# Finer interleaving of feature transposes, first feed-forward tiles, z tiles and layer-norm statistics on the PE and Pool engines

A Trainium2 kernel in raw Bass, reviewed for correctness before it was run.

## The reference

~~~python
import numpy as np
import jax
import jax.numpy as jnp
def _softmax(x, axis=-1):
    return jax.nn.softmax(x, axis=axis)
def _gelu(x):
    return jax.nn.gelu(x, approximate=True)
def _silu(x):
    return jax.nn.silu(x)
def _sigmoid(x):
    return jax.nn.sigmoid(x)
def _layernorm(x, axis=-1, eps=1e-5):
    m = jnp.mean(x, axis=axis, keepdims=True)
    v = jnp.var(x, axis=axis, keepdims=True)
    return (x - m) / jnp.sqrt(v + eps)
def _scatter_add(tgt, idx, src, axis=0):
    return tgt.at[idx].add(src)
def _segment_sum(src, seg, n):
    return jax.ops.segment_sum(src, seg, n)
kernel_name = 'mk_conv_seq_d2_conv_nchw1024_07f928'
def setup_inputs(seed: int = 0):
    np.random.seed(seed)
    _w = jnp.asarray
    def _rec_inputs():
        import jax
        import jax.numpy as jnp
        _gk = jax.random.key(seed)
        x = -0.0005207 + 1.001 * jax.random.normal(jax.random.fold_in(_gk, 1), (2, 1024, 32, 32), jnp.float32)
        return x
    x = _rec_inputs()
    def _L0_conv_setup():
        import jax, jax.numpy as jnp
        import numpy as np
        DIM = 32
        ED = DIM * DIM
        HID = ED * 4
        EPS = 1e-05
        def _ln(x, g, b):
            m = x.mean(axis=(-2, -1), keepdims=True)
            v = jnp.var(x, axis=(-2, -1), keepdims=True)
            return (x - m) * jax.lax.rsqrt(v + EPS) * g + b
        key = jax.random.key(seed)
        ks = jax.random.split(key, 10)
        b, s, d = (2, 1024, DIM)
        inp = {'x': jax.random.normal(ks[0], (b, s, d, d), dtype=jnp.float32), 'log_A': jax.random.normal(ks[1], (d,), dtype=jnp.float32) * 0.02, 'w_dt': jax.random.normal(ks[2], (d,), dtype=jnp.float32) / np.sqrt(d), 'b_dt': jnp.zeros((), dtype=jnp.float32), 'g_ssm': jnp.ones((d, d), dtype=jnp.float32), 'b_ssm': jnp.zeros((d, d), dtype=jnp.float32), 'g_ffn': jnp.ones((d, d), dtype=jnp.float32), 'b_ffn': jnp.zeros((d, d), dtype=jnp.float32), 'W1': jax.random.normal(ks[3], (ED, HID), dtype=jnp.float32) / np.sqrt(ED), 'bb1': jnp.zeros((HID,), dtype=jnp.float32), 'W2': jax.random.normal(ks[4], (HID, ED), dtype=jnp.float32) / np.sqrt(HID), 'bb2': jnp.zeros((ED,), dtype=jnp.float32)}
        return inp
    _L0_conv_all = _L0_conv_setup()
    _L0_conv_in = {k: v for k, v in _L0_conv_all.items() if k in ('log_A', 'w_dt', 'b_dt', 'g_ssm', 'b_ssm', 'g_ffn', 'b_ffn', 'W1', 'bb1', 'W2', 'bb2', )}
    del _L0_conv_all
    def _L1_conv_setup():
        import jax, jax.numpy as jnp
        import numpy as np
        import math
        B, CIN, CP, H, W = (16, 1024, 512, 32, 32)
        ORDER = 2
        GAMMA = 0.0001
        EPS = 1e-05
        def _rbf_kernel(t, p, g):
            b, c, h, w = t.shape
            n = c * h * w
            tf = t.reshape(b, n)
            pf = p.reshape(b, n)
            gf = g.reshape(b, n)
            beta = math.exp(-2.0 * GAMMA)
            alphas = [math.sqrt((2.0 * GAMMA) ** o / math.factorial(o) * beta) for o in range(ORDER + 1)]
            t_taylor = jnp.stack([jnp.float32(a) * tf ** o for o, a in enumerate(alphas)], axis=1)
            p_taylor = jnp.stack([jnp.float32(a) * pf ** o for o, a in enumerate(alphas)], axis=1)
            att = jnp.einsum('bkn,bn->bk', p_taylor, gf)
            out = jnp.einsum('bk,bkn->bn', att, t_taylor)
            return out.reshape(b, c, h, w)
        key = jax.random.key(seed)
        k = jax.random.split(key, 5)
        x = jax.random.normal(k[0], (B, CIN, H, W), dtype=jnp.float32)
        s_in = 1.0 / math.sqrt(CIN)
        s_p = 1.0 / math.sqrt(CP)
        Wt = jax.random.normal(k[1], (CP, CIN), dtype=jnp.float32) * s_in
        Wp = jax.random.normal(k[2], (CP, CIN), dtype=jnp.float32) * s_in
        Wg = jax.random.normal(k[3], (CP, CIN), dtype=jnp.float32) * s_in
        Wz = jax.random.normal(k[4], (CIN, CP), dtype=jnp.float32) * s_p
        gn_w = jnp.ones((CIN,), dtype=jnp.float32)
        gn_b = jnp.zeros((CIN,), dtype=jnp.float32)
        return {'x': x, 'Wt': Wt, 'Wp': Wp, 'Wg': Wg, 'Wz': Wz, 'gn_w': gn_w, 'gn_b': gn_b}
    _L1_conv_all = _L1_conv_setup()
    _L1_conv_in = {k: v for k, v in _L1_conv_all.items() if k in ('Wt', 'Wp', 'Wg', 'Wz', 'gn_w', 'gn_b', )}
    del _L1_conv_all
    return {
        "x": x,
        "L0_conv_log_A": _L0_conv_in["log_A"],
        "L0_conv_w_dt": _L0_conv_in["w_dt"],
        "L0_conv_b_dt": _L0_conv_in["b_dt"],
        "L0_conv_g_ssm": _L0_conv_in["g_ssm"],
        "L0_conv_b_ssm": _L0_conv_in["b_ssm"],
        "L0_conv_g_ffn": _L0_conv_in["g_ffn"],
        "L0_conv_b_ffn": _L0_conv_in["b_ffn"],
        "L0_conv_W1": _L0_conv_in["W1"],
        "L0_conv_bb1": _L0_conv_in["bb1"],
        "L0_conv_W2": _L0_conv_in["W2"],
        "L0_conv_bb2": _L0_conv_in["bb2"],
        "L1_conv_Wt": _L1_conv_in["Wt"],
        "L1_conv_Wp": _L1_conv_in["Wp"],
        "L1_conv_Wg": _L1_conv_in["Wg"],
        "L1_conv_Wz": _L1_conv_in["Wz"],
        "L1_conv_gn_w": _L1_conv_in["gn_w"],
        "L1_conv_gn_b": _L1_conv_in["gn_b"],
    }
def reference(x, L0_conv_log_A, L0_conv_w_dt, L0_conv_b_dt, L0_conv_g_ssm, L0_conv_b_ssm, L0_conv_g_ffn, L0_conv_b_ffn, L0_conv_W1, L0_conv_bb1, L0_conv_W2, L0_conv_bb2, L1_conv_Wt, L1_conv_Wp, L1_conv_Wg, L1_conv_Wz, L1_conv_gn_w, L1_conv_gn_b):
    import jax
    import jax.numpy as jnp
    def _L0_conv_ref(x, log_A, w_dt, b_dt, g_ssm, b_ssm, g_ffn, b_ffn, W1, bb1, W2, bb2):
        import jax, jax.numpy as jnp
        import numpy as np
        DIM = 32
        ED = DIM * DIM
        HID = ED * 4
        EPS = 1e-05
        def _ln(x, g, b):
            m = x.mean(axis=(-2, -1), keepdims=True)
            v = jnp.var(x, axis=(-2, -1), keepdims=True)
            return (x - m) * jax.lax.rsqrt(v + EPS) * g + b
        b, s, d, _ = x.shape
        xn = _ln(x, g_ssm, b_ssm)
        A_cont = -jnp.exp(log_A)
        dt = jax.nn.softplus(jnp.einsum('bsrc,c->bsr', xn, w_dt) + b_dt)
        log_a = dt * A_cont
        cs = jnp.cumsum(log_a, axis=1)
        log_M = cs[:, :, None, :] - cs[:, None, :, :]
        tmask = jnp.arange(s)[:, None] >= jnp.arange(s)[None, :]
        M = jnp.where(tmask[None, :, :, None], jnp.exp(log_M), 0.0)
        ssm_out = jnp.einsum('btjr,bjrc->btrc', M, xn) + x
        fn = _ln(ssm_out, g_ffn, b_ffn).reshape(b, s, d * d)
        h = jax.nn.gelu(fn @ W1 + bb1, approximate=False)
        y = (h @ W2 + bb2).reshape(b, s, d, d)
        return ssm_out + y
    def _L1_conv_ref(x, Wt, Wp, Wg, Wz, gn_w, gn_b):
        import jax, jax.numpy as jnp
        import numpy as np
        import math
        B, CIN, CP, H, W = (16, 1024, 512, 32, 32)
        ORDER = 2
        GAMMA = 0.0001
        EPS = 1e-05
        def _rbf_kernel(t, p, g):
            b, c, h, w = t.shape
            n = c * h * w
            tf = t.reshape(b, n)
            pf = p.reshape(b, n)
            gf = g.reshape(b, n)
            beta = math.exp(-2.0 * GAMMA)
            alphas = [math.sqrt((2.0 * GAMMA) ** o / math.factorial(o) * beta) for o in range(ORDER + 1)]
            t_taylor = jnp.stack([jnp.float32(a) * tf ** o for o, a in enumerate(alphas)], axis=1)
            p_taylor = jnp.stack([jnp.float32(a) * pf ** o for o, a in enumerate(alphas)], axis=1)
            att = jnp.einsum('bkn,bn->bk', p_taylor, gf)
            out = jnp.einsum('bk,bkn->bn', att, t_taylor)
            return out.reshape(b, c, h, w)
        t = jnp.einsum('oc,bchw->bohw', Wt, x)
        p = jnp.einsum('oc,bchw->bohw', Wp, x)
        g = jnp.einsum('oc,bchw->bohw', Wg, x)
        y = _rbf_kernel(t, p, g)
        z = jnp.einsum('oc,bchw->bohw', Wz, y)
        mu = jnp.mean(z, axis=(1, 2, 3), keepdims=True)
        var = jnp.mean((z - mu) ** 2, axis=(1, 2, 3), keepdims=True)
        zn = (z - mu) * jax.lax.rsqrt(var + EPS)
        zn = zn * gn_w[None, :, None, None] + gn_b[None, :, None, None]
        return zn + x
    def _gn(v, G=32, eps=1e-5):
        B_, C_, H_, W_ = v.shape
        g = v.reshape(B_, G, C_ // G, H_, W_)
        m = jnp.mean(g, axis=(2, 3, 4), keepdims=True)
        s = jnp.var(g, axis=(2, 3, 4), keepdims=True)
        return ((g - m) / jnp.sqrt(s + eps)).reshape(v.shape)
    def _ln_c(v, eps=1e-6):
        m = jnp.mean(v, axis=1, keepdims=True)
        s = jnp.var(v, axis=1, keepdims=True)
        return (v - m) / jnp.sqrt(s + eps)
    def _ln_t(v, eps=1e-5):
        m = jnp.mean(v, axis=-1, keepdims=True)
        s = jnp.var(v, axis=-1, keepdims=True)
        return (v - m) / jnp.sqrt(s + eps)
    def _to_tokens(v):
        B_, C_, H_, W_ = v.shape
        return v.reshape(B_, C_, H_ * W_).transpose(0, 2, 1)
    def _from_tokens(t, like):
        B_, C_, H_, W_ = like.shape
        return t.transpose(0, 2, 1).reshape(B_, C_, H_, W_)
    x = _L0_conv_ref(x, L0_conv_log_A, L0_conv_w_dt, L0_conv_b_dt, L0_conv_g_ssm, L0_conv_b_ssm, L0_conv_g_ffn, L0_conv_b_ffn, L0_conv_W1, L0_conv_bb1, L0_conv_W2, L0_conv_bb2)
    x = _L1_conv_ref(x, L1_conv_Wt, L1_conv_Wp, L1_conv_Wg, L1_conv_Wz, L1_conv_gn_w, L1_conv_gn_b)
    return x
_drawn_inputs = setup_inputs
def setup_inputs(seed=0):
    import zlib
    import numpy as np
    out = dict(_drawn_inputs(seed))
    spreads = {'L0_conv_g_ssm': (1.0, 0.2),
     'L0_conv_b_ssm': (0.0, 0.1),
     'L0_conv_g_ffn': (1.0, 0.2),
     'L0_conv_b_ffn': (0.0, 0.3),
     'L0_conv_bb1': (0.0, 0.305),
     'L0_conv_bb2': (0.0, 0.1),
     'L1_conv_gn_w': (1.0, 0.2),
     'L1_conv_gn_b': (0.0, 0.1)}
    factors = {'L0_conv_log_A': 8.0, 'L1_conv_Wt': 8.0, 'L1_conv_Wp': 8.0, 'L1_conv_Wg': 8.0}
    for name, (base, spread) in spreads.items():
        noise = np.random.default_rng([zlib.crc32(name.encode()), seed]).standard_normal(out[name].shape)
        drawn = base * np.exp(spread * noise) if base else spread * noise
        out[name] = jnp.asarray(drawn.astype(out[name].dtype))
    for name, factor in factors.items():
        out[name] = (out[name] * factor).astype(out[name].dtype)
    return out
~~~

## The kernel before

This version passed the check below.

Parts that the change does not touch are left out, as marked.

~~~python
import math
import concourse.bass as bass
from concourse import mybir
F32 = mybir.dt.float32
F32R = mybir.dt.float32r
ACT = mybir.ActivationFunctionType
ALU = mybir.AluOpType
AX_X = mybir.AxisListType.X
P = 128
HALF = 512
B, S, ED, HID, CP = 2, 1024, 1024, 4096, 512
D = 32
ST, KT = S // P, ED // P
JB = 4
ROUNDS = HID // P // JB
OT = CP // P
RPT = P // D
LN_EPS = 1e-5
GAMMA = 1e-4
ALPHA2 = [(2.0 * GAMMA) ** k / math.factorial(k) * math.exp(-2.0 * GAMMA) for k in range(3)]
W1_SLABS = HID // P
SLABS = 2 * W1_SLABS + 4 * OT
TILES_FF = 2 * W1_SLABS
TILES_GP = TILES_FF + 4 * OT
TILES_T = TILES_GP + 2 * OT
TILES = TILES_T + 2 * ST
ROWS_Y = 1 + ST * ROUNDS
TR_AT = 1
BC_AT = 10
BACK_AT = BC_AT + KT // 2
BACKS = 2 * (2 * ST - BACK_AT)
CONST_DMAS = 1 + 2 * RPT
ACT_NORM = ST // 2
NORMS = 2 * ST - ACT_NORM
X_ACT = ST // 2
C_GS, C_BS, C_GF, C_BF, C_B1, C_GN, C_BN = 0, 8, 16, 24, 32, 64, 72
COLS = 80
def build(nc, x, slabs, w2, cols, bb2, w_dt, log_a, b_dt, consts, spread, out):
    K = 1024
# ... lines 40 to 94 left out
    A = nc.alloc_psum_tensor("A", [P, 4, HALF], F32)
    C = nc.alloc_psum_tensor("C", [P, 4, HALF], F32)
# ... lines 97 to 101 left out
    for n in ("const_in", "slab_in0", "slab_in1", "out_done", "ones_ready", "drow_ready", "negA_ready", "dtw_ready",
              "stats", "rows_ready", "ve_ready", "rstd_ready", "norm_ready", "tr_done", "xnT_ready", "dt_done", "xr_in", "spread_in", "tables_in", "bb2_in", "fn_lo", "nmr_ready", "norm_act", "x_norm_act", "xnT_dve", "decay_zero", "decay_hi_ready", "spread_ready", "fn_hi",
              "abs_ready", "relu_ready", "exp_ready", "log_ready", "sp_ready", "decay_ready", "bc_done", "scanned",
              "back_done", "radd_done", "bb2_added", "fn_tr_done", "fn_parts", "fn_split",
              "w_hi_ready", "w_ready", "tileA", "gelu_parts", "hid_split", "tileC", "yadded",
              "x1_hi", "x1_split", "g_ready", "pg_ready", "p_used", "s3_ready", "tot_done", "coef_ready",
              "t_lin", "t_used", "y_parts", "y_split", "z_ready", "z_stats", "zmv_ready", "mu_done", "mu_ready",
              "zw_ready", "var_done", "zve_ready", "zrstd_ready", "zscale_ready", "zbias_ready", "zn_ready",
              "add_dve", "add_pool", "dve_c", "alpha_ready", "b1_ready"):
        sem[n] = nc.alloc_semaphore(n)
    x_in = [nc.alloc_semaphore(f"x_in{i}") for i in range(ST)]
# ... lines 113 to 116 left out
    def load_slab(sp, b, pos, slot, src):
        if not (isinstance(pos, int) and pos + SLABS * b < 2):
            sp.wait_ge(sem["w_ready"], pos + SLABS * b - 1)
        sp.dma_start(raw[:, slot, :], src).then_inc(slab_in[slot], 16)
    with nc.Block() as block:
        def adds(b):
            on_pool = [c for c in range(ST) if c % 2 or (b + 1 < B and c == ST - 2)]
            return on_pool, [c for c in range(ST) if c not in on_pool]
        def adds_before(b, who):
            return sum(len(adds(i)[who]) for i in range(b))
        def added(b, c):
            who = 0 if c in adds(b)[0] else 1
            return ("add_pool", "add_dve")[who], adds_before(b, who) + adds(b)[who].index(c) + 1
        def xnT(b, h):
            if b:
                return "xnT_ready", 2 * KT * b - KT // 2 + h + 1
            if h < KT:
                return "xnT_ready", h + 1
            return ("xnT_dve", (h - KT) // 2 + 1) if h % 2 else ("xnT_ready", KT + (h - KT) // 2 + 1)
        @block.sync
        def _(sp):
# ... lines 138 to 151 left out
            for b in range(B):
# ... lines 153 to 162 left out
                for m in range(W1_SLABS + 2, W1_SLABS + 4 * OT):
                    load_slab(sp, b, m + W1_SLABS, m % 2, slabs[m])
                    x0 = 2 * (m - W1_SLABS - 3)
                    if b + 1 < B and 0 <= x0 < ST:
                        if x0 == 0:
                            sp.wait_ge(sem["tileC"], ROWS_Y * (b + 1))
# ... lines 169 to 180 left out
        def fn_cut(i):
            return (slice(None), i % KT, slice(i // KT * HALF, (i // KT + 1) * HALF))
        def fn_bank(i):
            if i < KT:
                return C[:, i % 4, :]
            i = (i - KT) % 6
            return A[:, 2 * i + 1, :] if i < 2 else C[:, i - 2, :]
        @block.gpsimd
        def _(pool):
# ... lines 190 to 192 left out
                pool.wait_ge(sem["w_hi_ready"], SLABS * b + pos + 1)
                nc.gpsimd.tensor_tensor(lo, raw[:, slot, :], hi.bitcast(F32), ALU.subtract).then_inc(sem["w_ready"], 1)
            def low1(b, pos, ring):
                low(b, pos, pos_slot(pos), w1_hi[:, ring, :], w1_lo[:, ring, :])
            def pos_slot(pos):
                return pos % 2
            def inv_std(n, tiles, negative_mean=False, together=1):
                for st in tiles[::together]:
                    c = slice(st, st + together)
                    pool.wait_ge(sem["stats"], n + st + together)
                    nc.gpsimd.tensor_scalar(ve[:, c], mv[:, c, 1], LN_EPS, None, ALU.add).then_inc(sem["ve_ready"], together)
                    pool.wait_ge(sem["ve_ready"], n + st + together)
                    nc.gpsimd.tensor_tensor(rstd[:, c], ve[:, c], mhalf[:, 0:together], ALU.pow)\
                        .then_inc(sem["rstd_ready"], together)
                    if negative_mean and st < ACT_NORM:
                        pool.wait_ge(sem["rstd_ready"], n + st + together)
                        for t in range(st, st + together):
                            nc.gpsimd.tensor_scalar(nmr[:, t:t + 1], mv[:, t, 0:1], rstd[:, t:t + 1], -1.0, ALU.mult, ALU.mult)\
                                .then_inc(sem["nmr_ready"], 1)
            def z_inv_std(b):
                pool.wait_ge(sem["zve_ready"], b + 1)
                nc.gpsimd.tensor_tensor(zw[:, 3:4], zw[:, 2:3], mhalf[:, 0:1], ALU.pow).then_inc(sem["zrstd_ready"], 1)
            def z_adds(b, tiles):
                for c in tiles:
                    pool.wait_ge(sem["zn_ready"], ST * b + c + 1)
                    nc.gpsimd.tensor_tensor(zsb[:, c, :], zsb[:, c, :], acc[b][:, c, :], ALU.add)\
                        .then_inc(sem["add_pool"], 1)
            def clear_decay():
                for part_of in (decay_hi, decay_lo):
                    nc.gpsimd.memset(part_of[:].bitcast(F32), 0.0).then_inc(sem["decay_zero"], 1)
            clear_decay()
            pool.wait_ge(sem["ones_ready"], 2)
            inv_std(0, range(ST), negative_mean=True)
            low1(0, 0, 0)
            low1(0, 1, 1)
            for b in range(B):
                n0 = 2 * ST * b + ST
                if b == 0:
                    inv_std(n0, range(ST), negative_mean=True)
                else:
                    on_pool = adds(b - 1)[0]
                    z_inv_std(b - 1)
                    z_adds(b - 1, on_pool[:2])
                    inv_std(n0, range(ST // 2), negative_mean=True, together=4)
                    z_adds(b - 1, on_pool[2:3])
                    inv_std(n0, range(ST // 2, ST), together=4)
                    z_adds(b - 1, on_pool[3:])
                for i in range(1, 2 * KT, 2):
                    cut = fn_cut(i)
                    pool.wait_ge(sem["fn_hi"], 2 * KT * b + i + 1)
                    nc.gpsimd.tensor_tensor(act_lo[cut], part[:, i % 4, :], act_hi[b][cut].bitcast(F32), ALU.subtract)\
                        .then_inc(sem["fn_lo"], 1)
                with pool.Fori(0, ROUNDS) as g:
                    low(b, 8 * g + 2, 0, w2_hi[:, 0, :], w2_lo[:, 0, :])
                    low(b, 8 * g + 3, 1, w2_hi[:, 1, :], w2_lo[:, 1, :])
                    low(b, 8 * g + 4, 0, w1_hi[:, 0, :], w1_lo[:, 0, :])
                    low(b, 8 * g + 5, 1, w2_hi[:, 2, :], w2_lo[:, 2, :])
                    low(b, 8 * g + 6, 0, w1_hi[:, 1, :], w1_lo[:, 1, :])
                    low(b, 8 * g + 7, 1, w2_hi[:, 3, :], w2_lo[:, 3, :])
                    low(b, 8 * g + 8, 0, w1_hi[:, 0, :], w1_lo[:, 0, :])
                    low(b, 8 * g + 9, 1, w1_hi[:, 1, :], w1_lo[:, 1, :])
                for m in range(W1_SLABS + 2, W1_SLABS + 4 * OT):
                    if b + 1 < B and W1_SLABS + 3 * OT <= m < W1_SLABS + 3 * OT + 2:
                        h = (m - W1_SLABS - 3 * OT) * ST // 2
                        inv_std(2 * ST * (b + 1), range(h, h + ST // 2))
                    if b + 1 < B and m == W1_SLABS + 4 * OT - 2:
                        pool.wait_ge(sem["y_split"], 2 * OT * (b + 1))
                        clear_decay()
                    low1(b, m + W1_SLABS, m % 2)
                if b + 1 < B:
                    low1(b + 1, 0, 0)
                    low1(b + 1, 1, 1)
            z_inv_std(B - 1)
            z_adds(B - 1, adds(B - 1)[0])
        @block.scalar
        def _(act):
            def high(b, pos, loads, slot, dst, free):
                act.wait_ge(slab_in[slot], 16 * loads)
                if free:
                    act.wait_ge(sem[free[0]], free[1])
                nc.scalar.activation(dst, raw[:, slot, :], ACT.Copy).then_inc(sem["w_hi_ready"], 1)
            def high1(b, m):
                pos = m if m < 2 else m + W1_SLABS
                last = m - 2 if m >= 2 else m + W1_SLABS + 4 * OT - 2
                done = 2 * (last + 1) if last < W1_SLABS + 3 * OT else TILES_T + 4 * (last - W1_SLABS - 3 * OT + 1)
                done += TILES * (b if m >= 2 else b - 1)
                high(b, pos, SLABS // 2 * b + pos // 2 + 1, pos % 2, w1_hi[:, m % 2, :], ("tileA", done) if done > 0 else None)
            def transposed(b, h):
                k, n = h % KT, h // KT
# ... lines 282 to 323 left out
            for b in range(B):
# ... lines 325 to 330 left out
                for i in range(2 * KT):
                    k = i % KT
                    act.wait_ge(sem["fn_tr_done"], 2 * KT * b + i + 1)
                    if i >= 4:
                        act.wait_ge(sem["fn_lo" if i % 2 else "fn_split"], KT * b + (i - 4) // 2 + 1)
                    nc.scalar.activation(part[:, i % 4, :], fn_bank(i), ACT.Identity, bias=col[:, C_BF + k:C_BF + k + 1],
                                         scale=col[:, C_GF + k:C_GF + k + 1]).then_inc(sem["fn_parts"], 1)
                if b:
                    act.wait_ge(sem["out_done"], 16 * ST * b)
                act.wait_ge(sem["fn_split"], KT * (b + 1))
                act.wait_ge(sem["fn_lo"], KT * (b + 1))
                def gelus(g, j):
                    for n in range(2):
                        i = 2 * j + n
                        u = TILES_FF * b + 8 * g + i
                        act.wait_ge(sem["tileA"], TILES * b + 8 * g + (3 if isinstance(g, int) and i == 1 else i + 1))
                        if not isinstance(u, int) or u >= 4:
                            act.wait_ge(sem["hid_split"], u - 3)
                        nc.scalar.activation(part[:, i % 4, :], A[:, i % 4, :], ACT.Gelu, bias=b1g[:, j:j + 1])
                        nc.scalar.activation(hid_hi[:, j, n * HALF:(n + 1) * HALF], A[:, i % 4, :], ACT.Gelu,
                                             bias=b1g[:, j:j + 1]).then_inc(sem["gelu_parts"], 1)
                def ff_round(g):
                    n0 = SLABS // 2 * b + 4 * g + 2
                    u0 = TILES * b + 8 * g
                    last = ("tileC", ROWS_Y * b + ST * g + 1)
                    high(b, 8 * g + 2, n0, 0, w2_hi[:, 0, :], last)
                    high(b, 8 * g + 3, n0, 1, w2_hi[:, 1, :], None)
                    act.wait_ge(sem["b1_ready"], ROUNDS * b + g + 1)
                    gelus(g, 0)
                    high(b, 8 * g + 4, n0 + 1, 0, w1_hi[:, 0, :], ("tileA", u0 + (3 if isinstance(g, int) else 2)))
                    high(b, 8 * g + 5, n0 + 1, 1, w2_hi[:, 2, :], None)
                    gelus(g, 1)
                    high(b, 8 * g + 6, n0 + 2, 0, w1_hi[:, 1, :], ("tileA", u0 + 4))
                    high(b, 8 * g + 7, n0 + 2, 1, w2_hi[:, 3, :], None)
                    gelus(g, 2)
                    gelus(g, 3)
                    high(b, 8 * g + 8, n0 + 3, 0, w1_hi[:, 0, :], ("tileA", u0 + 6))
                    high(b, 8 * g + 9, n0 + 3, 1, w1_hi[:, 1, :], ("tileA", u0 + 8))
                ff_round(0)
                with act.Fori(1, ROUNDS) as g:
# ... lines 371 to 382 left out
                for i in range(2 * OT):
                    act.wait_ge(sem["t_used"], 2 * OT * b + i + 1)
                    nc.scalar.activation(part[:, i % 4, :], part[:, i % 4, :], ACT.Identity, bias=coef[:, 0:1])\
                        .then_inc(sem["y_parts"], 1)
# ... lines 387 to 391 left out
                for i in range(2 * ST):
                    act.wait_ge(sem["tileA"], TILES * b + TILES_T + i + 1)
                    if b + 1 < B and i % 2 == 0:
                        act.wait_ge(sem["norm_ready"], NORMS * (b + 1) - X_ACT + i // 2 + 1)
                    nc.scalar.activation(zsb[:, i // 2, (i % 2) * HALF:(i % 2 + 1) * HALF], A[:, i % 4, :], ACT.Copy)\
                        .then_inc(sem["z_ready"], 1)
                    if b + 1 < B and TR_AT <= i < TR_AT + KT:
                        transposed(b + 1, 2 * (i - TR_AT))
                        transposed(b + 1, 2 * (i - TR_AT) + 1)
                    if b + 1 < B and i == TR_AT + KT - 1:
                        decays(b + 1)
                    if i % 4 == 3 and i < 8:
                        high1(b, W1_SLABS + 3 * OT + 2 + i // 4)
                    elif i == 11 and b + 1 < B:
                        high1(b + 1, 0)
                if b + 1 < B:
# ... lines 408 to 410 left out
        def _(dve):
# ... lines 412 to 426 left out
            def minus_abs(b):
                dve.wait_ge(sem["dt_done"], b + 1)
                V = C[:, 3, 0:S // 4]
# ... lines 430 to 448 left out
            for st in range(ST):
# ... lines 450 to 452 left out
                if st == ST - 2:
                    dve.wait_ge(sem["tables_in"], 32)
                    dve.wait_ge(sem["const_in"], 16 * CONST_DMAS)
                    nc.vector.tensor_scalar(dtw[:], mask, wcol[:, 0:1], None, ALU.mult).then_inc(sem["dtw_ready"], 1)
            tile_mv(0, ST - 1)
            for st in range(ST - 2, ST):
# ... lines 459 to 480 left out
            def scan(b, k):
                dve.wait_ge(sem["bc_done"], KT * b + k + 1)
                nc.vector.tensor_tensor_scan(hs[:, k, :], flat(pair(C if b else A, k)), hs[:, k, :], 0.0, ALU.mult, ALU.add)\
                    .then_inc(sem["scanned"], 1)
            def residual(b, k):
# ... lines 486 to 491 left out
            for b in range(B):
                n0 = 2 * ST * b
                if b == 0:
                    for k in range(KT + 1):
                        if k < KT:
                            scan(0, k)
                        if k:
                            residual(0, k - 1)
                else:
                    for k in range(BACKS + 2, KT):
                        residual(b, k)
                dve.wait_ge(sem["radd_done"], KT * (b + 1))
                def ln_stats(st):
                    tile_stats(n0 + ST, st, acc[b])
                    if st:
                        tile_mv(n0 + ST, st - 1)
                def fn_part(i):
                    if i < 2 * KT:
                        if b and i < KT:
                            name, v = added(b - 1, i)
                            dve.wait_ge(sem[name], v)
                        dve.wait_ge(sem["fn_parts"], 2 * KT * b + i + 1)
                        nc.vector.tensor_copy(act_hi[b][fn_cut(i)], part[:, i % 4, :]).then_inc(sem["fn_hi"], 1)
                    if i % 2:
                        h = i - 1
                        split_part(h, "fn_hi", 2 * KT * b + h + 1, (act_lo[fn_cut(h)], act_hi[b][fn_cut(h)]))\
                            .then_inc(sem["fn_split"], 1)
                for st in range(ST):
                    ln_stats(st)
                tile_mv(n0 + ST, ST - 1)
                if b:
                    for c in adds(b - 1)[1]:
                        z_add(b - 1, c)
                for i in range(2 * KT):
                    fn_part(i)
                    if i < ST - ACT_NORM:
                        normalise(n0 + ST, ACT_NORM + i, acc[b], xn)
                dve.wait_ge(sem["norm_act"], ACT_NORM * (b + 1))
                def hid_parts(g):
                    for i in range(2 * JB):
                        cut = (slice(None), i // 2, slice((i % 2) * HALF, (i % 2 + 1) * HALF))
                        split_part(i, "gelu_parts", TILES_FF * b + 8 * g + i + 1, (hid_lo[cut], hid_hi[cut]))\
                            .then_inc(sem["hid_split"], 1)
                def round_bias(g):
                    nc.vector.tensor_scalar(b1g[:, 0:JB], col[:, bass.ds(C_B1 + JB * g, JB)], 0.0, None, ALU.add)\
                        .then_inc(sem["b1_ready"], 1)
                round_bias(0)
# ... lines 539 to 581 left out
                for i in range(2 * OT + 1):
                    if i < 2 * OT:
# ... lines 584 to 589 left out
                        nc.vector.tensor_tensor(part[:, i % 4, :], A[:, i % 4, :], part[:, i % 4, :], ALU.mult)\
                            .then_inc(sem["t_used"], 1)
                    if i:
                        h = i - 1
                        cut = (slice(None), h // 2, slice((h % 2) * HALF, (h % 2 + 1) * HALF))
                        split_part(h, "y_parts", 2 * (2 * OT * b + i), (hid_lo[cut], hid_hi[cut])).then_inc(sem["y_split"], 1)
                    if b + 1 < B and i < ST:
                        x_stats(b + 1, i)
                if b + 1 < B:
# ... lines 599 to 610 left out
                                normalise(n1, st, x_land[b + 1], xe)
                        elif i == TR_AT + KT - 1:
                            minus_abs(b + 1)
                            softplus(b + 1)
                            decay_split(b + 1)
                        elif i >= BACK_AT:
                            residual(b + 1, 2 * (i - BACK_AT))
                            residual(b + 1, 2 * (i - BACK_AT) + 1)
                        elif i >= BC_AT:
                            scan(b + 1, 2 * (i - BC_AT))
                            scan(b + 1, 2 * (i - BC_AT) + 1)
                dve.wait_ge(sem["z_stats"], 2 * ST * (b + 1))
                nc.vector.bn_aggr(zmv[:, 0:2], zst[:].rearrange("p a c -> p (a c)")).then_inc(sem["zmv_ready"], 1)
                dve.wait_ge(sem["zmv_ready"], b + 1)
                if b + 1 < B:
                    residual(b + 1, BACKS)
                dve.wait_ge(sem["mu_done"], b + 1)
                link(nc.vector.tensor_scalar(zmv[:, 2:3], A[:, 3, 0:1], 1.0 / P, None, ALU.mult))
                link(nc.vector.tensor_tensor(zmv[:, 3:4], zmv[:, 0:1], zmv[:, 2:3], ALU.subtract))
                link(nc.vector.tensor_tensor(zmv[:, 4:5], zmv[:, 3:4], zmv[:, 3:4], ALU.mult))
                nc.vector.tensor_tensor(zw[:, 0:1], zmv[:, 4:5], zmv[:, 1:2], ALU.add).then_inc(sem["zw_ready"], 1)
                if b + 1 < B:
                    residual(b + 1, BACKS + 1)
                dve.wait_ge(sem["var_done"], b + 1)
                nc.vector.tensor_scalar(zw[:, 2:3], A[:, 3, 8:9], 1.0 / P, LN_EPS, ALU.mult, ALU.add)\
                    .then_inc(sem["zve_ready"], 1)
                dve.wait_ge(sem["zrstd_ready"], b + 1)
                nc.vector.tensor_scalar(zscale[:], col[:, C_GN:C_GN + ST], zw[:, 3:4], None, ALU.mult)\
                    .then_inc(sem["zscale_ready"], 1)
                dve.wait_ge(sem["zscale_ready"], b + 1)
                link(nc.vector.tensor_scalar(zbias[:], zscale[:], zmv[:, 2:3], -1.0, ALU.mult, ALU.mult))
                nc.vector.tensor_tensor(zbias[:], zbias[:], col[:, C_BN:C_BN + ST], ALU.add).then_inc(sem["zbias_ready"], 1)
            for c in adds(B - 1)[1]:
                z_add(B - 1, c)
        @block.tensor
        def _(pe):
            def three(dst, hi, lo, rhs_hi, rhs_lo, first, last):
                nc.tensor.matmul(dst, hi, rhs_hi, start=first, stop=False)
                nc.tensor.matmul(dst, hi, rhs_lo, start=False, stop=False)
                return nc.tensor.matmul(dst, lo, rhs_hi, start=False, stop=last)
            def slab_tile(bank, ring, n, off=0, kn=KT, width=P, before=None):
                for k in range(kn):
                    if before:
                        before(k)
                    c = slice(k * width + off, k * width + off + P)
                    r = slice(n * HALF, (n + 1) * HALF)
                    last = three(A[:, bank, :], w1_hi[:, ring, c], w1_lo[:, ring, c], act_hi[b][:, k, r], act_lo[:, k, r],
                                 k == 0, k == kn - 1)
                return last.then_inc(sem["tileA"], 1)
            pe.wait_ge(sem["tables_in"], 32)
            pe.wait_ge(sem["ones_ready"], 2)
            def transpose_x(b, h):
                k, n = h % KT, h // KT
                if k == 0 and b == 0 and n == 0:
                    pe.wait_ge(sem["x_norm_act"], X_ACT)
                elif k == 0:
                    pe.wait_ge(sem["norm_ready"], NORMS * b - X_ACT + ST // 2 * (n + 1))
                if h >= 3:
                    name, v = xnT(b, h - 3)
                    pe.wait_ge(sem[name], v)
                for q in range(ST // 2):
                    i = nc.tensor.transpose(C[:, h % 3, q * P:(q + 1) * P],
                                            xe[:, n * ST // 2 + q, k * P:(k + 1) * P], ident)
                i.then_inc(sem["tr_done"], 1)
            def rows_dt(b, h):
                k, n = h % KT, h // KT
                name, v = xnT(b, h)
                pe.wait_ge(sem[name], v)
                for j in (2 * n, 2 * n + 1):
                    i = nc.tensor.matmul(C[j * D:(j + 1) * D, 3, 0:S // 4], dtw[:, k, :],
                                         hs[:, k, j * S // 4:(j + 1) * S // 4], start=k == 0, stop=k == KT - 1)
                if h == 2 * KT - 1:
                    i.then_inc(sem["dt_done"], 1)
            for h in range(2 * KT):
                transpose_x(0, h)
                if h == 2:
                    pe.wait_ge(sem["dtw_ready"], 1)
                if h >= 2:
                    rows_dt(0, h - 2)
            rows_dt(0, 2 * KT - 2)
            rows_dt(0, 2 * KT - 1)
            pe.wait_ge(sem["spread_ready"], 1)
            def spread_decay(b, k):
                if k >= 2:
                    pe.wait_ge(sem["scanned"], KT * b + k - 1)
                for n in range(2):
                    for low, decay in enumerate((decay_hi, decay_lo)):
                        i = nc.tensor.matmul(pair(C if b else A, k)[:, n, :], spread_s[:, k, :],
                                             decay[:, n * HALF:(n + 1) * HALF], start=not low, stop=low == 1)
                i.then_inc(sem["bc_done"], 1)
            def scan_back(b, k):
                pe.wait_ge(sem["scanned"], KT * b + k + 1)
                if k >= 2:
                    pe.wait_ge(sem["radd_done"], KT * b + k - 1)
                dst = flat(pair(C, k))
                for st in range(ST):
                    i = nc.tensor.transpose(dst[:, st * P:(st + 1) * P], hs[:, k, st * P:(st + 1) * P], ident)
                i.then_inc(sem["back_done"], 1)
            pe.wait_ge(sem["decay_ready"], 4)
            for k in range(KT + 1):
                if k < KT:
                    spread_decay(0, k)
                if k:
                    scan_back(0, k - 1)
            for b in range(B):
                if b:
                    for k in range(BACKS + 2, KT):
                        scan_back(b, k)
                def transpose_fn(i):
                    n, k = i // KT, i % KT
                    if k == 0 and n == 0:
                        pe.wait_ge(sem["norm_act"], ACT_NORM * (b + 1))
                    elif k == 0:
                        pe.wait_ge(sem["norm_ready"], NORMS * (b + 1) - X_ACT)
                    if 4 <= i < KT:
                        pe.wait_ge(sem["fn_parts"], 2 * KT * b + i - 3)
                    elif i >= KT + 2:
                        pe.wait_ge(sem["fn_parts"], 2 * KT * b + i - 5)
                    for q in range(ST // 2):
                        ins = nc.tensor.transpose(fn_bank(i)[:, q * P:(q + 1) * P],
                                                  xn[:, n * ST // 2 + q, k * P:(k + 1) * P], ident)
                        if i == 0 and q == 0:
                            ins.then_inc(sem["tileC"], 1)
                    ins.then_inc(sem["fn_tr_done"], 1)
                pe.wait_ge(sem["radd_done"], KT * (b + 1))
                for i in range(KT):
                    transpose_fn(i)
                def ff_round(g):
                    for i in (0, 2, 1, 3, 4, 5, 6, 7) if isinstance(g, int) else range(2 * JB):
                        j, n = i // 2, i % 2
                        if n == 0:
                            pe.wait_ge(sem["w_ready"], SLABS * b + slab_pos(g, j) + 1)
                        if not isinstance(g, int) or i >= 4:
                            pe.wait_ge(sem["gelu_parts"], TILES_FF * b + 8 * g + i - 3)
                        if isinstance(g, int) and i == 1:
                            pe.wait_ge(sem["fn_split"], KT * (b + 1))
                            pe.wait_ge(sem["fn_lo"], KT * (b + 1))
                        slab_tile(i % 4, j % 2, n, before=feature_tile if isinstance(g, int) and i == 0 else None)
                    for st in range(ST):
                        v = ST * ROUNDS * b + ST * g + st
                        if not isinstance(v, int) or v >= 2:
                            pe.wait_ge(sem["yadded"], v - 1)
                        for j in range(JB):
                            if st == 0:
                                pe.wait_ge(sem["w_ready"], SLABS * b + 8 * g + W2_POS[j] + 1)
                                pe.wait_ge(sem["hid_split"], TILES_FF * b + 8 * g + 2 * j + 2)
                            s = slice(st * P, (st + 1) * P)
                            for n in range(2):
                                r = slice(n * HALF, (n + 1) * HALF)
                                ins = three(pair(C, st)[:, n, :], hid_hi[:, j, s], hid_lo[:, j, s], w2_hi[:, j, r],
                                            w2_lo[:, j, r], j == 0, j == JB - 1)
                        ins.then_inc(sem["tileC"], 1)
                def feature_tile(k):
                    transpose_fn(KT + k)
                    pe.wait_ge(sem["fn_lo" if k % 2 else "fn_split"], KT * b + k // 2 + 1)
                ff_round(0)
                with pe.Fori(1, ROUNDS) as g:
                    ff_round(g)
                def gp_tiles(o):
                    for w in range(2):
                        pe.wait_ge(sem["w_ready"], SLABS * b + 2 * W1_SLABS + 2 * o + w + 1)
                        if isinstance(o, int):
                            pe.wait_ge(sem["gelu_parts"], TILES_FF * (b + 1))
                        elif w == 0:
                            pe.wait_ge(sem["g_ready"], 2 * OT * b + 2 * o)
                        else:
                            pe.wait_ge(sem["p_used"], OT * b + o)
                        for n in range(2):
                            for k in range(KT):
                                if isinstance(o, int) and w == 0 and n == 0:
                                    pe.wait_ge(sem["x1_split"], ST * b + k + 1)
                                c = slice(k * P, (k + 1) * P)
                                r = slice(n * HALF, (n + 1) * HALF)
                                ins = three(A[:, 2 * w + n, :], w1_hi[:, w, c], w1_lo[:, w, c], act_hi[b][:, k, r],
                                            act_lo[:, k, r], k == 0, k == KT - 1)
                            ins.then_inc(sem["tileA"], 1)
                gp_tiles(0)
                with pe.Fori(1, OT) as o:
                    gp_tiles(o)
                def t_tile(o, i):
                    if i % 2 == 0:
                        pe.wait_ge(sem["w_ready"], SLABS * b + 2 * W1_SLABS + 2 * OT + o + 1)
                    slab_tile(i % 4, (i // 2) % 2, i % 2)
                pe.wait_ge(sem["g_ready"], 2 * OT * (b + 1))
                for i in range(2):
                    t_tile(0, i)
                pe.wait_ge(sem["s3_ready"], b + 1)
                nc.tensor.matmul(C[:, 0, 0:3], ones[:], s3[:, 0:3], start=True, stop=True).then_inc(sem["tot_done"], 1)
                pe.wait_ge(sem["p_used"], OT * (b + 1))
                for i in range(2, 2 * OT):
                    if i >= 4:
                        pe.wait_ge(sem["t_used"], 2 * OT * b + i - 3)
                    t_tile(i // 2, i)
                pe.wait_ge(sem["t_used"], 2 * OT * (b + 1))
                for i in range(2 * ST):
                    q, sub, n = i // 4, (i // 2) % 2, i % 2
                    if i % 4 == 0:
                        pe.wait_ge(sem["w_ready"], SLABS * b + 2 * W1_SLABS + 3 * OT + q + 1)
                    if i >= 4:
                        pe.wait_ge(sem["z_ready"], 2 * ST * b + i - 3)
                    for k in range(OT):
                        if i < 2:
                            pe.wait_ge(sem["y_split"], 2 * OT * b + 2 * k + n + 1)
                        c = slice(k * 2 * P + sub * P, k * 2 * P + (sub + 1) * P)
                        r = slice(n * HALF, (n + 1) * HALF)
                        ins = three(A[:, i % 4, :], w1_hi[:, q % 2, c], w1_lo[:, q % 2, c], hid_hi[:, k, r],
                                    hid_lo[:, k, r], k == 0, k == OT - 1)
                    ins.then_inc(sem["tileA"], 1)
                    if b + 1 < B and TR_AT <= i < TR_AT + KT:
                        for h in (2 * (i - TR_AT), 2 * (i - TR_AT) + 1):
                            transpose_x(b + 1, h)
                            if h >= 2:
                                rows_dt(b + 1, h - 2)
                    if b + 1 < B and i == TR_AT + KT - 1:
                        rows_dt(b + 1, 2 * KT - 2)
                        rows_dt(b + 1, 2 * KT - 1)
                    if b + 1 < B and i >= BACK_AT:
                        if i == BACK_AT:
                            pe.wait_ge(sem["scanned"], KT * (b + 2))
                        scan_back(b + 1, 2 * (i - BACK_AT))
                        scan_back(b + 1, 2 * (i - BACK_AT) + 1)
                    elif b + 1 < B and i >= BC_AT:
                        if i == BC_AT:
                            pe.wait_ge(sem["decay_ready"], 4 * (b + 2))
                        spread_decay(b + 1, 2 * (i - BC_AT))
                        spread_decay(b + 1, 2 * (i - BC_AT) + 1)
                if b + 1 < B:
                    scan_back(b + 1, BACKS)
                    scan_back(b + 1, BACKS + 1)
                pe.wait_ge(sem["zmv_ready"], b + 1)
                nc.tensor.matmul(A[:, 3, 0:2], ones[:], zmv[:, 0:2], start=True, stop=True).then_inc(sem["mu_done"], 1)
                pe.wait_ge(sem["zw_ready"], b + 1)
                nc.tensor.matmul(A[:, 3, 8:9], ones[:], zw[:, 0:1], start=True, stop=True).then_inc(sem["var_done"], 1)
def kernel(**inputs):
    import numpy as np
    import concourse.bacc as bacc
    from concourse.bass_utils import run_bass_kernel_spmd
    v = {k: np.asarray(a) for k, a in inputs.items()}
    def slab(wt, width):
        r, c = wt.shape
        return wt.reshape(r // P, P, c // width, width).transpose(2, 1, 0, 3).reshape(c // width, P, r // P * width)
    wt, wp, wg, wz = (v["L1_conv_" + n].T for n in ("Wt", "Wp", "Wg", "Wz"))
# ... lines 853 to 855 left out
    row_of = (np.arange(ED) // D)
    onehot = (row_of[:, None] == np.arange(D)[None, :]).astype(np.float32)
    arrays = {
        "x": v["x"].reshape(B, S, ED),
# ... lines 860 to 873 left out
    args = [nc.dram_tensor(k, a.shape, mybir.dt.from_np(a.dtype), kind="ExternalInput").ap() for k, a in arrays.items()]
    out = nc.dram_tensor("out", (B, S, ED), F32, kind="ExternalOutput").ap()
# ... lines 876 to 879 left out
~~~

## The change

The change aims to take stalls out of the tensor engine. In the first feed-forward round the second-half feature transposes run two steps behind the first tile's contraction, and the last two run ahead of tile 2. Tile 1 then waits for each feature part as it needs it. The z tiles wait only for their own PSUM bank to be released by the t stage, and the second batch's first four inverse deviations are computed in pairs so that normalising can start sooner.

~~~diff
--- before.py
+++ after.py
@@ -232,9 +232,9 @@
                 else:
                     on_pool = adds(b - 1)[0]
                     z_inv_std(b - 1)
                     z_adds(b - 1, on_pool[:2])
-                    inv_std(n0, range(ST // 2), negative_mean=True, together=4)
+                    inv_std(n0, range(ST // 2), negative_mean=True, together=2)
                     z_adds(b - 1, on_pool[2:3])
                     inv_std(n0, range(ST // 2, ST), together=4)
                     z_adds(b - 1, on_pool[3:])
                 for i in range(1, 2 * KT, 2):
@@ -650,9 +650,9 @@
                 return nc.tensor.matmul(dst, lo, rhs_hi, start=False, stop=last)
             def slab_tile(bank, ring, n, off=0, kn=KT, width=P, before=None):
                 for k in range(kn):
                     if before:
-                        before(k)
+                        before(n, k)
                     c = slice(k * width + off, k * width + off + P)
                     r = slice(n * HALF, (n + 1) * HALF)
                     last = three(A[:, bank, :], w1_hi[:, ring, c], w1_lo[:, ring, c], act_hi[b][:, k, r], act_lo[:, k, r],
                                  k == 0, k == kn - 1)
@@ -741,12 +741,14 @@
                         if n == 0:
                             pe.wait_ge(sem["w_ready"], SLABS * b + slab_pos(g, j) + 1)
                         if not isinstance(g, int) or i >= 4:
                             pe.wait_ge(sem["gelu_parts"], TILES_FF * b + 8 * g + i - 3)
+                        if isinstance(g, int) and i == 2:
+                            transpose_fn(2 * KT - 2)
+                            transpose_fn(2 * KT - 1)
                         if isinstance(g, int) and i == 1:
-                            pe.wait_ge(sem["fn_split"], KT * (b + 1))
-                            pe.wait_ge(sem["fn_lo"], KT * (b + 1))
-                        slab_tile(i % 4, j % 2, n, before=feature_tile if isinstance(g, int) and i == 0 else None)
+                            pe.wait_ge(sem["fn_parts"], 2 * KT * (b + 1) - 1)
+                        slab_tile(i % 4, j % 2, n, before=feature_tile if isinstance(g, int) and i < 2 else None)
                     for st in range(ST):
                         v = ST * ROUNDS * b + ST * g + st
                         if not isinstance(v, int) or v >= 2:
                             pe.wait_ge(sem["yadded"], v - 1)
@@ -759,11 +761,12 @@
                                 r = slice(n * HALF, (n + 1) * HALF)
                                 ins = three(pair(C, st)[:, n, :], hid_hi[:, j, s], hid_lo[:, j, s], w2_hi[:, j, r],
                                             w2_lo[:, j, r], j == 0, j == JB - 1)
                         ins.then_inc(sem["tileC"], 1)
-                def feature_tile(k):
-                    transpose_fn(KT + k)
-                    pe.wait_ge(sem["fn_lo" if k % 2 else "fn_split"], KT * b + k // 2 + 1)
+                def feature_tile(n, k):
+                    pe.wait_ge(sem["fn_lo" if k % 2 else "fn_split"], KT * b + KT // 2 * n + k // 2 + 1)
+                    if n == 0 and k >= 2:
+                        transpose_fn(KT + k - 2)
                 ff_round(0)
                 with pe.Fori(1, ROUNDS) as g:
                     ff_round(g)
                 def gp_tiles(o):
@@ -800,14 +803,15 @@
                 for i in range(2, 2 * OT):
                     if i >= 4:
                         pe.wait_ge(sem["t_used"], 2 * OT * b + i - 3)
                     t_tile(i // 2, i)
-                pe.wait_ge(sem["t_used"], 2 * OT * (b + 1))
                 for i in range(2 * ST):
                     q, sub, n = i // 4, (i // 2) % 2, i % 2
                     if i % 4 == 0:
                         pe.wait_ge(sem["w_ready"], SLABS * b + 2 * W1_SLABS + 3 * OT + q + 1)
-                    if i >= 4:
+                    if i < 4:
+                        pe.wait_ge(sem["t_used"], 2 * OT * (b + 1) - 3 + i)
+                    else:
                         pe.wait_ge(sem["z_ready"], 2 * ST * b + i - 3)
                     for k in range(OT):
                         if i < 2:
                             pe.wait_ge(sem["y_split"], 2 * OT * b + 2 * k + n + 1)
~~~

## The check

The check is the build for the chip, then a run in the instruction-level simulator with its race detector on. The run must end, and the outputs must be finite and agree with the reference within bounds. The ways it can end:

A. it passes
B. a data race: two accesses to the same memory (SBUF, PSUM or DRAM) that nothing orders, a PSUM bank conflict among them
C. a semaphore race: a wait that different increments can meet, or an increment or clear that is not ordered with a wait and can change what the wait sees
D. deadlock or hang: instructions wait on each other for ever, whether the build finds the cycle, the simulator stops, or the run times out
E. NaN or inf turns up in an output or on the way
F. wrong values: finite, but they differ from the reference by more than the check allows
G. a read of memory that was never written or still holds another tile's data, or an access out of bounds
H. the build refuses the kernel: no space, an operand or instruction that the hardware rules do not allow, or a check of the builder such as low-precision accumulation
I. the chip stops the program with an error

## The review, before the run

**PSUM banks under the moved transposes (highest risk).** `fn_bank` puts parts 8 and 9 in A1 and A3, parts 10–13 in C0–C3, and parts 14 and 15 in A1 and A3 again.
- Inside `transpose_fn`, `elif i >= KT + 2` waits for `fn_parts` ≥ 16b+i-5. Part 10 needs 5 (part 4 out of C0), part 14 needs 9 (part 8 out of A1) and part 15 needs 10 (part 9 out of A3). All are right and do not depend on the call site.
- The tile order is 0, 2, 1, 3. Tile 0 writes A0 while transposes 8–13 go to other banks. Transposes 14 and 15 are issued before tile 2, which writes A2.
- Tile 1 writes A1 after `fn_parts` ≥ 16(b+1)-1, so ScalarE has read part 14.
- Tile 3 writes A3 and has no direct wait for part 15. Tile 1's last step waits for `fn_lo` ≥ 8b+4+3+1 = 8(b+1). That count comes from Pool's part 15, which waited for `fn_hi` 16(b+1), which VectorE raised after `fn_parts` 16(b+1). The read of A3 is ordered.
- By the Trainium skill's PSUM page, a first matmul clears written-bits only in its own bank. Transposes in other banks therefore leave tile 0's open group intact.

**A0 before transpose 8.** Tile 0's first matmul now precedes the `norm_ready` wait.
- For b=0 the A readers are scans, closed by `radd_done`.
- For b=1, ScalarE's z reads of A0 are closed by `z_stats`, then `zmv_ready`, before the mu matmul.
- VectorE's mu and var reads of A3 precede its normalisation, and transpose 8 still waits for that before A3 is reused.

**Feature operands.** Part 8n+k is number 4n+k//2+1 in its parity's count, which is what `feature_tile(n, k)` waits for. `fn_split` and `fn_lo` each imply that the `act_hi` copy is done. Tile 2 uses only half 0, completed by tile 0's waits. Tile 1 waits part by part.

**Deadlock.** The split of even part h runs after VectorE copies part h+1.
- Tile 0 needs at most part 7, and transposes 0–7 are already issued.
- Tile 1 needs up to part 15, and transposes 8–15 are issued before it.
- ScalarE's ring wait for part i needs only the split of part i-4.
- Transpose 8 needs VectorE's four normalisations, which sit among parts 0–3 and need no later transpose.
- Tile 2's `w_ready` wait now precedes transposes 14 and 15. Pool's `low1` for position 1 comes before the batch's `fn_lo` loop, so there is no cycle.

**Late reads of `xn`.** ScalarE still waits for `fn_split` and `fn_lo` ≥ 8(b+1) before the gelus and w2 writes. That implies all sixteen transposes are complete, even if buffers share memory.

**z tiles.** The t tiles use A[i%4] for i = 0..7. z tile i (i < 4) waits for `t_used` ≥ 8(b+1)-3+i, which is 5, 6, 7, 8 for b=0. Those are exactly the releases of t tiles 4–7 from banks 0–3. `y_split` still gates each k of tiles 0 and 1. Tile 1's last wait is 8(b+1), so the x transposes that follow begin with the t stage finished, as before. No bank is shared between the PE and a reader in flight, which the same PSUM page names as a collision.

**`together=2`.** Groups start at st=0 and 2. They wait for `stats` n+2 and n+4 and raise `ve_ready` and `rstd_ready` by 2 each. `nmr_ready` still rises four times. Columns are disjoint between pairs. The waits are earlier but in the same Pool order, so no cycle appears. `radd_done` precedes every statistic, so `acc` is complete.

**Other checks.** The `tileA` and `tileC` totals and tile order are unchanged. The only caller that passes `before` matches its new arguments. Each semaphore whose wait changed has one incrementing engine. Shapes, dtypes and accumulation order are the same, so the values are too.

**Least trusted place:** A3 at tile 3, which has no direct wait and is protected through the `fn_lo` chain. The chain closes.

A 93%, B 3%, C 1%, D 1%, E 0%, F 1%, G 1%, H 0%, I 0%.

Forecast: A

## The result

The version passed the check.

## An earlier try

An earlier version of this change failed with a data race:

~~~text
PsumBankConflict: PSUM bank conflict (core 0): PE WRITE(A) and the earlier Activation READ(A) both use PSUM bank 1, partitions 0-31, and nothing orders them: the earlier instruction is Activation instruction #55 and engine PE is only synchronized with Activation instructions through #50. Two engines may not access one 2048-byte PSUM bank within the same 32-partition quadrant at the same time, reads included and whether or not their bytes overlap (here partitions 0-127 on Activation and 0-127 on PE): the bank is one single-ported RAM per partition and the hardware does not arbitrate. On trn2 the NEFF runs to completion and NRT reports TRAINIUM_NC_ERROR_TYPE_PSUM_COLLISION (NRT_EXEC_COMPLETED_WITH_ERR, code 1004), a colliding read can return corrupted data and a colliding Activation or DVE write is mostly dropped; measured for every pairing of a PE write, an Activation read or write and a DVE read or write in one block, clean across quadrants and across banks. Order the two with a semaphore wait, or put them on different banks. (neuron-cc's scheduler fences such pairs, in a pass concourse does not run; Tile serializes the accesses to each PSUM bank.)
[cut]
~~~

From that version to this one:

~~~diff
--- before.py
+++ after.py
@@ -739,18 +739,20 @@
                     for i in (0, 2, 1, 3, 4, 5, 6, 7) if isinstance(g, int) else range(2 * JB):
                         j, n = i // 2, i % 2
                         if n == 0:
                             pe.wait_ge(sem["w_ready"], SLABS * b + slab_pos(g, j) + 1)
                         if not isinstance(g, int) or i >= 4:
                             pe.wait_ge(sem["gelu_parts"], TILES_FF * b + 8 * g + i - 3)
                         if isinstance(g, int) and i == 2:
                             transpose_fn(2 * KT - 2)
                             transpose_fn(2 * KT - 1)
+                        if isinstance(g, int) and i == 1:
+                            pe.wait_ge(sem["fn_parts"], 2 * KT * (b + 1) - 1)
                         slab_tile(i % 4, j % 2, n, before=feature_tile if isinstance(g, int) and i < 2 else None)
                     for st in range(ST):
                         v = ST * ROUNDS * b + ST * g + st
                         if not isinstance(v, int) or v >= 2:
                             pe.wait_ge(sem["yadded"], v - 1)
                         for j in range(JB):
                             if st == 0:
                                 pe.wait_ge(sem["w_ready"], SLABS * b + 8 * g + W2_POS[j] + 1)
                                 pe.wait_ge(sem["hid_split"], TILES_FF * b + 8 * g + 2 * j + 2)
~~~

## Which parts matter

Each of these was run through the same check:

- the change without its part at lines 745 to 748 (from `if isinstance(g, int) and i == 1:`) of the kernel before: deadlocked ("DeadlockException: Deadlock detected! / simulate(): machine quiescent with 10 timeline(s) still parked — deadlock: /   core 0 I-1783: parked on SemWait { wait: SyncWait { sync_type: semaphore, id: 141, ant_name: Some("fn_parts"), wait_mode: sem_ge_imm, wait_value: Some(15), wait_reg: None }, receive_overhead_ns: 7 }")
- the change without its part at lines 804 to 804 (from `pe.wait_ge(sem["t_used"], 2 * OT * (b + 1))`) of the kernel before: passed the check

## Why

The second-half feature transposes already stood inside tile 0 of the first feed-forward round. The change delays them there and replaces tile 1's two waits for all the split parts, so the PSUM banks that those waits also released need other waits. `fn_bank` puts part 14 in A[:, 1, :] and part 15 in A[:, 3, :]. The tile order in the round is 0, 2, 1, 3.

**Bank A1, tile 1.** The transpose of part 14 writes A1 before tile 2. ScalarE reads it into `part`, and then tile 1 writes the same bank. The line `pe.wait_ge(sem["fn_parts"], 2 * KT * (b + 1) - 1)` asks for 15 parts when b is 0, and the fifteenth is part 14.

The earlier try had everything except that line and failed with a bank conflict between a PE write of A and an Activation read of A in bank 1. Without the line, the strongest knowledge PE has at tile 1's first matmul reaches part 9. Transpose 15 waits for `fn_parts` ≥ 16b+10, and `feature_tile(1, 0)` waits for `fn_split` ≥ 8b+5, which is part 8's split, made after part 9 is there. Part 14 is five ScalarE parts later, and the report's #50 and #55 are also five apart. Linking those numbers to the parts is an inference. Waiting for the feature operands was not enough, because the operand for k=0 is part 8 while the bank belongs to part 14.

**Bank A3, tile 3.** No direct wait covers part 15. Tile 1's last step waits for `fn_lo` ≥ 8b+4+3+1 = 8(b+1). Pool raises that count after `fn_hi` 16(b+1), which VectorE raises after `fn_parts` 16(b+1). Putting tile 3 before tile 1 would drop this chain (not run).

**Who issues the last transposes.** `feature_tile` now issues only parts 8 to 13 (`KT + k - 2` for k from 2 to 7). The block at `i == 2` must issue 14 and 15.

The run without the part at lines 745 to 748 deadlocked. Reverting that part must also drop the inserted transposes, since with them issued the old waits would be met.
- In PE's code, tile 1 comes after tiles 0 and 2 and waits for `fn_split` 8.
- In VectorE's code, `fn_part(14)` comes after part 13 and waits for `fn_parts` 15, the wait in the message.
- In ScalarE's code, part 14 comes after part 13 and waits for `fn_tr_done` 15.

So PE waits for VectorE, VectorE for ScalarE, and ScalarE for a transpose that no instruction issues. In the passing version that transpose stands before tile 1, so the new wait can be met.

**z tiles.** Tiles 0 to 3 wait for `t_used` ≥ 8(b+1)-3+i, that is 5, 6, 7, 8 when b is 0. These release t tiles 4 to 7 in banks 0 to 3. The run that restored the single full wait also passed, so removing it is not needed for a correct result. A threshold one too low on z tile 0 would leave its own wait short of the release of t tile 4 in bank 0 (not run). For tiles 1 to 3, tile 0's last `y_split` wait, 8b+7, already comes after VectorE's last t multiply in that engine's code.

**`together=2`.** Each group waits for `stats` n+2 or n+4 and raises `ve_ready` and `rstd_ready` by 2. `nmr_ready` still rises four times. An increment smaller than the group would starve the wait that follows it (not run).

**Not settled.** No run isolates the two-step transpose delay, the A3 chain, the z thresholds or `together=2`. The earlier try's report does not show whether other conflicts stood behind the first one or whether values were wrong. Nothing shown measures the gain in time.

## On a chip

No run on a chip is shown, so whether PE really stalls less there is open. According to the Trainium skill's PSUM page, the hardware does not arbitrate bank collisions and a collision needs the accesses to overlap in time; the race detector's pass rests on declared order, so the A1 and A3 arguments carry over as far as the semaphore waits in the code do.

## The review in hindsight

The forecast of A was right. The step that decided it was "Tile 1 writes A1 after `fn_parts` ≥ 16(b+1)-1, so ScalarE has read part 14." The earlier try, which lacked only this wait, failed with a conflict on bank 1 between a PE write and an Activation read.

The review also kept the bank question apart from the operand question. It noted that tile 1 waits "part by part" for its features, and still asked separately who had last read A1 and A3.

The statement "transposes 8–15 are issued before it" matters in the same way. The run that reverted the part at lines 745 to 748 deadlocked, with `fn_parts` stuck below 15.

On the z tiles, the count 5, 6, 7, 8 agrees with both the pass and the variant with the full wait restored. The A3 chain, named as the least trusted place, fits the pass, but no run tested it alone. No real flaw shows.

## What to carry to other kernels

When a broad wait is replaced by finer waits on operands, list every PSUM bank the broad wait also released, and find a new wait for the last reader of each. An operand may be ready long before the bank's previous content has been read: in the earlier try, waits reaching part 9 did not cover the read of part 14. When work moves out of a loop body, count that every index is still issued somewhere before the first wait that depends on it, because a missing producer parks every engine downstream.
